# A change to a kernel

A Trainium2 kernel in raw Bass. Each change is traced through the code before it is run; then its result is given, and at the end why.

## The inputs

From the reference program:

~~~python
kernel_name = 'mk_flamingo_gated_d1_seqx_r4_45ef9e'
~~~

The reference program's inputs, by name, type and shape:

~~~text
x: float32 [4, 512, 512]
ctx_1024: float32 [4, 512, 256]
g_xattn: float32 [1]
g_ffn: float32 [1]
L0_xattn_in_proj_w: float32 [512, 256]
L0_xattn_conv_w: float32 [512, 1, 4]
L0_xattn_conv_b: float32 [512]
L0_xattn_x_proj_w: float32 [48, 512]
L0_xattn_dt_proj_w: float32 [512, 16]
L0_xattn_dt_proj_b: float32 [512]
L0_xattn_A_log: float32 [512, 16]
L0_xattn_D: float32 [512]
L0_ffn_w1: float32 [2048, 512]
L0_ffn_w2: float32 [2048, 512]
L0_ffn_w3: float32 [512, 2048]
~~~

## The kernel

This version passes the check below. Parts that the changes do not touch are left out, as marked.

~~~python
from contextlib import ExitStack
import concourse.bass as bass
from concourse import mybir
from concourse.alu_op_type import AluOpType as ALU
ACT = mybir.ActivationFunctionType
AX = mybir.AxisListType
F32 = mybir.dt.float32
BF16 = mybir.dt.bfloat16
F8 = mybir.dt.float8e4
F16 = mybir.dt.float16
P = 128
NB, L, DM = 4, 512, 512
DC = 256
NS, RANK = 16, 16
NE = DM // P
KC = DC // P
FF = 2048
KF = FF // P
NCH = FF // 512
TAPS = 4
WCOLS = DM * FF // P
GN = 2
STEPS = NS // GN
PER = NE * STEPS
ALL = NB * PER
NH = 6
LEAD = 4
MAGIC = 12582912.0
MAGIC16 = 1536.0
FRONT = {1: -1, 2: 8, 3: 17}
TOTAL = 19
SUMS = 36
PAIR = {2: 25, 3: 37, 4: 49, 5: 64, 6: 87, 7: 99}
ROWS = RANK + 2 * NS
WC = 2048
NW = 3 * WCOLS // WC
SPLIT = (2, 3)
HALF = L // 2
END = 13
SLOTS = ALL - LEAD + 1
TILE = (38, 44, 50, 56, 70, 76, 82, 88, 94, 100, 106, 112, 118, 124, 130, 136)
def tile_slot(i):
    return TILE[i]
BY_VECTOR = (14, 16, 25, 45, 49, 53, 62, 67, 68, 73, 77)
def c_by_vector(k):
    return k in BY_VECTOR
def split(k):
    return k // PER in SPLIT
class Line:
    def __init__(self, sem, book, name, step=1):
        self.sem, self.at, self.step, self.n = sem, book.setdefault(name, {}), step, 0
        self.known = bool(book.get("known"))
    def did(self, ins, mark=None):
        ins.then_inc(self.sem, self.step)
        self.n += self.step
        if mark is not None:
            self.at[mark] = self.n
    def now(self):
        return self.sem, self.n
    def of(self, mark):
        return self.sem, self.at[mark] if self.known else self.at.get(mark, self.step)
def build(nc, book, x, ctx_t, in_w, xp_w, dt_w, weights, consts, out):
    u_dram = nc.dram_tensor("u_scratch", [NB, P, NE, L], F32).ap()
    xd_dram = nc.dram_tensor("xd_scratch", [NB, ROWS, L], F32).ap()
    with ExitStack() as ctx:
        def sb(name, shape, dt=F32):
            return ctx.enter_context(nc.sbuf_tensor(name, shape, dt))
        def sem(name):
            return ctx.enter_context(nc.semaphore(name))
        def line(name):
            return Line(sem("s_" + name), book, name)
        def loads(name):
            return Line(sem("d_" + name), book, name, 16)
# ... lines 74 to 87 left out
        dbank = [ctx.enter_context(nc.psum_tensor(f"da{i}", [P, GN, L], F32)) for i in range(2)]
        bank_y, bank_a, bank_b, bank_t = [ctx.enter_context(nc.psum_tensor(f"bank_{n}", [P, 512], F32))
                                          for n in "yabt"]
        def view(of, at, *shape):
            n = 1
            for m in shape:
                n *= m
            v = of[:, at:at + n]
            if len(shape) == 2:
                v = v.rearrange("p (a b) -> p a b", a=shape[0])
            if len(shape) == 3:
                v = v.rearrange("p (a b c) -> p a b c", a=shape[0], b=shape[1])
            return v
# ... lines 101 to 132 left out
        def small(n=1):
            a = next(col)
            for _ in range(n - 1):
                next(col)
            return sm[:, a:a + n]
# ... lines 138 to 163 left out
        PV, PA, PG = line("prep_vector"), line("prep_scalar"), line("prep_pool")
        FV, FA, FP = line("front_vector"), line("front_scalar"), line("front_tensor")
        GV, GA, GP = line("softplus_vector"), line("softplus_scalar"), line("dt_proj_tensor")
        HA = line("state_scalar")
        CV = line("vector_products")
        BV, BP = line("first_products"), line("first_rows_of_b")
        ZV, ZA, ZG, ZP = line("z_vector"), line("z_scalar"), line("z_pool"), line("z_tensor")
        WV, WA, WP = line("weight_vector"), line("weight_scalar"), line("weight_tensor")
        YV, YA = line("y_vector"), line("y_scalar")
        MV, MA, MP, MG = line("mlp_vector"), line("mlp_scalar"), line("mlp_tensor"), line("mlp_pool")
# ... lines 174 to 176 left out
        def where(k):
            return k // PER, k // STEPS % NE, k % STEPS
        def where_split(k):
            r = k % PER
            return k // PER, r // 16, r // 4 % NE, 4 * (r % 4)
        def quarters(of):
            return of.rearrange("p (n t) -> p n t", n=4)
        def flat(of):
            return of.rearrange("p a b -> p (a b)")
        def u_at(b, e):
            return u_s[:, e, :] if b else u2[e]
        def in_bank(b, e):
            return bank_y if b == 1 and e == 0 else conv_bank(e)
        def conv_bank(e):
            return (bank_b, bank_a)[e % 2]
        def in_proj(pe, b, e, bank):
            for k in range(KC):
                if b == 0 and e == 0:
                    pe.wait_ge(*d_ctx0[k].of("all"))
                mm = pe.matmul(bank[:, :], ipw[:, k, e * P:(e + 1) * P], ctx_sb[b % 2][:, k, :],
                               start=(k == 0), stop=(k == KC - 1))
            FP.did(mm, ("in", b, e))
        def x_proj(pe, b, e):
            pe.wait_ge(*(FV if b else FA).of(("u", b, e)))
            if b > 1 and e == 0:
                pe.wait_ge(*FA.of(("xd", b - 1)))
                if b == NB - 1:
                    pe.wait_ge(*WV.of("mean"))
            elif b and e == 0:
                pe.wait_ge(*GV.of(("du", NE - 1)))
            mm = pe.matmul(bank_t[0:ROWS, :], xpw[:, e, :], u_at(b, e), start=(e == 0), stop=(e == NE - 1))
            if e == NE - 1:
                FP.did(mm, ("xp", b))
        def dt_bank(g):
            return (bank_a, bank_b, bank_a, bank_t)[g] if g < NE else (bank_a, bank_b)[g % 2]
        def dt_proj(pe, g):
# ... lines 213 to 220 left out
            elif g % 2 == 0:
# ... lines 222 to 227 left out
                if n > 3:
                    pe.wait_ge(*MV.of(("g", tile_before(n), NCH - 1)))
            else:
                if n == 2:
# ... lines 232 to 234 left out
                else:
                    pe.wait_ge(*MV.of(("h", tile_before(n), NCH - 1)))
            if b in SPLIT:
                h, p = g // 2 % 2, g % 2
# ... lines 239 to 247 left out
        def tile_before(n):
            return max(i for i in range(END) if tile_slot(i) < PAIR[n])
        def pair_before(i):
            for n in PAIR:
                if (tile_slot(i - 1) if i else PAIR[2]) < PAIR[n] < tile_slot(i):
                    return n
        def conv_tensor(pe, b, e):
            pe.wait_ge(*FA.of(("ev", b, e)))
            if b == 1 and e == 0:
                pe.wait_ge(*PV.of("diag_w"))
                pe.wait_ge(*GV.of(("du", 1)))
            for k in range(TAPS):
                mm = pe.matmul(conv_bank(e)[:, :], diag_w[:, e, k, :], xpad[e % 2][:, k:k + L],
                               start=(k == 0), stop=(k == TAPS - 1))
            FP.did(mm, ("conv", b, e))
        def x_dbl_scalar(act, b):
            act.wait_ge(*FP.of(("xp", b)))
            if b:
                act.wait_ge(*d_bw.of(("bw", b - 1)))
            else:
                act.wait_ge(*PG.of("ones_row"))
            FA.did(act.activation(xd[0:ROWS, :], bank_t[0:ROWS, :], ACT.Copy), ("xd", b))
        def dt_scalar(act, g):
            act.wait_ge(*GP.of(("dt", g)))
            ins = act.activation(dt2[g % 4], dt_bank(g)[:, :], ACT.Softplus)
            if g:
                GA.did(ins)
                ins = act.activation(dt_bank(g)[:, :], dt_bank(g)[:, :], ACT.Softplus)
            GA.did(ins, ("dt", g))
        def du_vector(v, g):
            v.wait_ge(*GA.of(("dt", g)))
            if g >= NE:
                v.wait_ge(*d_u[g // 2 % 2].of(g // 2))
                v.wait_ge(s_m1, m1_done(STEPS * (g - 3) - 1))
            GV.did(v.tensor_tensor(du2[g % 4], dt_bank(g)[:, :] if g else dt2[0], u2[g % 4], ALU.mult), ("du", g))
        def spread_bank(n):
            return (bank_b, bank_y, bank_a, bank_t)[n]
        def spread_tensor(pe, n):
            if n == 0:
                pe.wait_ge(*PV.of("pick"))
            if n == 1:
                pe.wait_ge(*FA.of(("ev", 1, 0)))
            if n == 2:
                pe.wait_ge(*GA.of(("dt", 0)))
            BP.did(pe.matmul(spread_bank(n)[:, :], pick[:, n, :], xd[:, :], start=True, stop=True), n)
        def first_products(v, n):
            v.wait_ge(*BP.of(n))
            if n == 0:
                v.wait_ge(*GV.of(("du", 0)))
            BV.did(v.tensor_tensor(hh[n // GN][:, n % GN, :], spread_bank(n)[:, :], du2[0], ALU.mult), n)
        def warm(pe, n, bank):
            for _ in range(n):
                pe.matmul(bank[:, :], spare[:, 0:P], spare[:, :], start=True, stop=True)
# ... lines 301 to 313 left out
        def first_front_vector(v):
            for e, k in ((0, 2), (0, 1), (0, 0), (1, 2), (1, 1), (2, 2), (1, 0), (2, 1), (3, 2), (2, 0), (3, 1), (3, 0)):
                if k == 2:
                    v.wait_ge(*FA.of(("ev", 0, e)))
                    if e == 0:
                        v.wait_ge(*PG.of("xpad"))
                else:
                    v.wait_ge(*FV.of(("tap", e, k + 1)))
                FV.did(v.scalar_tensor_tensor(out=acc0[e], in0=xpad0[e][:, k:k + L], scalar=cw[:, e, k:k + 1],
                                              in1=acc0[e], op0=ALU.mult, op1=ALU.add), ("tap", e, k))
        def front_scalar(act, b, k):
            e = (k - FRONT[b]) // 2
            if 0 <= e < NE and (k - FRONT[b]) % 2 == 0:
                act.wait_ge(*FP.of(("in", b, e)))
                if b == 1 and e < 2:
                    act.wait_ge(*PG.of("xpad"))
                FA.did(act.activation(xpad[e % 2][:, 3:3 + L], in_bank(b, e)[:, :], ACT.Copy), ("ev", b, e))
            if 0 <= e - 1 < NE and (k - FRONT[b]) % 2 == 0:
                e -= 1
                act.wait_ge(*FP.of(("conv", b, e)))
                act.activation(vbuf[e % 2], conv_bank(e)[:, :], ACT.Identity, bias=cb[:, e:e + 1])
                FA.did(act.activation(conv_bank(e)[:, :], conv_bank(e)[:, :], ACT.Tanh, bias=cb[:, e:e + 1]), ("th", b, e))
        def front_vector(v, b, k):
            e = (k - FRONT[b]) // 2 - 1
            if 0 <= e < NE and (k - FRONT[b]) % 2 == 0:
                v.wait_ge(*FA.of(("th", b, e)))
                if e % 2 == 0 and b > 1:
                    v.wait_ge(*d_uw[e // 2].of(b - 1))
                FV.did(v.scalar_tensor_tensor(out=u_s[:, e, :], in0=conv_bank(e)[:, :], scalar=1.0, in1=vbuf[e % 2],
                                              op0=ALU.add, op1=ALU.mult), ("u", b, e))
# ... lines 344 to 375 left out
        def variance_scalar(act):
            act.wait_ge(*ZV.of("rows"))
            act.wait_ge(*PV.of("consts"))
            ZA.did(act.activation(rstd_h, xmv[:, :, 1], ACT.Identity, bias=eps), "var")
        def z_scales(act, b):
            n = slice(NE * b, NE * (b + 1))
            if b == 0:
                act.wait_ge(*ZG.of("rstd"))
                act.activation(rstd_h, rstd, ACT.Copy, scale=0.5)
            for i in range(NE * b, NE * (b + 1)):
                ins = act.activation(zmr[:, i:i + 1], xmv[:, i, 0:1], ACT.Copy, scale=rstd[:, i:i + 1])
            ZA.did(ins)
            act.wait_ge(*ZA.now())
            act.activation(zbias[:, n], zmr[:, n], ACT.Copy, scale=-1.0)
            ZA.did(act.activation(zbias_h[:, n], zmr[:, n], ACT.Copy, scale=-0.5), ("scales", b))
        def z_slot(i):
            return (26, 28, 30, 31, 36, 42, 48, 54, 68, 74, 80, 86, 98, 104, 110, 117)[i]
        def z_turn_slot(i):
            b, q = i // NE, i % NE
            return z_slot(i) + (1 if b == 0 else 2)
        def z_turned_by(i):
            return i - NE if i < NE * (NB - 1) else i - NE + 1
        def z_turned_in(i):
            return i + NE if i < 2 * NE else i + NE - 1 if 2 * NE < i < 3 * NE + 1 else None
        def z_parts(i):
            b, q = i // NE, i % NE
            if b not in SPLIT:
                return [(slice(0, L), i, xin[:, q, :])]
            h, p = q // 2, q % 2
            return [(slice(HALF * j, HALF * (j + 1)), NE * b + 2 * p + j,
                     xin[:, 2 * p + j, HALF * h:HALF * (h + 1)]) for j in range(2)]
        def z_at(i):
            return xr if i < NE else gbuf[:, i % NE, :]
        def z_scalar(act, i):
# ... lines 410 to 414 left out
            else:
# ... lines 416 to 420 left out
                else:
                    act.wait_ge(*MV.of(("g", z_turned_by(i) - 1, NCH - 1)))
            act.wait_ge(*ZA.of(("scales", b)))
            for part, n, rows in z_parts(i):
                act.activation(z_at(i)[:, part], rows, ACT.Identity, bias=zbias[:, n:n + 1], scale=rstd[:, n:n + 1])
# ... lines 426 to 428 left out
        def z_vector(v, i):
            v.wait_ge(*ZA.of(("z", i)))
            ZV.did(v.scalar_tensor_tensor(out=z_at(i), in0=(bank_a if i >= NE else bank_b)[:, :], scalar=1.0,
                                          in1=z_at(i), op0=ALU.add, op1=ALU.mult), ("zz", i))
        def z_turn_tensor(pe, i):
            b, q = i // NE, i % NE
            pe.wait_ge(*ZV.of(("zz", i)))
            if i == 0:
                pe.wait_ge(*FA.of(("xd", NB - 1)))
            elif b == 0:
                pe.wait_ge(*YV.of(("p", i - 1)))
            else:
                pe.wait_ge(*MA.of(("xqT", z_turned_by(i))))
            for c in range(NE):
                mm = pe.transpose(bank_t[:, c * P:(c + 1) * P], z_at(i)[:, c * P:(c + 1) * P], ident[:, :])
            ZP.did(mm, ("zt", i))
        def z_turn_scalar(act, i):
            act.wait_ge(*ZP.of(("zt", i)))
            if i == NE:
                act.wait_ge(*WV.of("gx"))
            ZA.did(act.activation(gbuf[:, i % NE, :], bank_t[:, :], ACT.Identity, scale=gx_h), ("gT", i))
        def columns(of, q):
            return of[:, :, q * P:(q + 1) * P]
        def by_rows(of):
            return of.rearrange("p (c d) -> p c d", c=NE)
        def y_keep(act, g):
            act.wait_ge(s_sum, STEPS * (g + 1))
            YA.did(act.activation(gbuf[:, g, :], bank_y[:, :], ACT.Copy), ("y", g))
        def y_first(v, g):
            v.wait_ge(*ZP.of(("zt", g)))
            v.wait_ge(*YA.of(("y", g)))
            YV.did(v.scalar_tensor_tensor(out=bank_t[:, :], in0=bank_t[:, :], scalar=gx_h, in1=gbuf[:, g, :],
                                          op0=ALU.mult, op1=ALU.mult))
            v.wait_ge(*YV.now())
            YV.did(v.tensor_tensor(columns(x2[0], g), by_rows(bank_t[:, :]), columns(xin, g), ALU.add), ("p", g))
        def gate(v, g):
            b, q = g // NE, g % NE
            v.wait_ge(s_sum, STEPS * (g + 1))
            v.wait_ge(*ZA.of(("gT", g)))
            YV.did(v.tensor_tensor(bank_y[:, :], bank_y[:, :], gbuf[:, q, :], ALU.mult))
            if b in SPLIT:
# ... lines 470 to 483 left out
        def x_done(i):
            b = i // NE
            if b == 0:
                return YV.of(("p", NE - 1))
            return YV.of(("y", NE * b + (1 if b in SPLIT and i % NE < 2 else NE - 1)))
        def sum_slot(i):
            return (8, 8, 9, 9, 11, 12, 12, 13, 15, 16, 17, 18)[i]
        def sum_stage(i):
            return (1, 2, 0)[i % 3]
        def round_slot(i):
            return (20, 21, 23, 24, 25, 26, 28, 29, 30, 32, 33, 34)[i]
        def sign_slot(i):
            return round_slot(i) + 1
        def round_stage(i):
            return (0, 2, 0, 2, 5, 0, 3, 4, 5, 0, 3, 4)[i]
        def place_before(i):
            return (None, None, 0, 1, None, 2, None, None, 4, 5, 6, 7)[i]
        def weight_sum(act, i):
            s = stage[sum_stage(i)]
            act.wait_ge(*d_stage[sum_stage(i)].of(("sum", i)))
            WA.did(act.activation(s, s, ACT.Abs, accum_out=wsum[:, i:i + 1]), ("sum", i))
        def weight_sum_vector(v, i):
            v.wait_ge(*d_stage[sum_stage(i)].of(("sum", i)))
            WV.did(v.tensor_reduce(wsum[:, i:i + 1], stage[sum_stage(i)], AX.X, ALU.add, apply_absolute_value=True),
                   ("sum", i))
        def weight_total(pe):
            pe.wait_ge(*WA.of(("sum", NW - 2)))
            pe.wait_ge(*WV.of(("sum", NW - 1)))
            pe.wait_ge(*FA.of(("xd", NB - 2)))
            WP.did(pe.matmul(bank_t[:, 0:NW], ones[:, :], wsum, start=True, stop=True), "total")
        def column_sums(pe):
            pe.wait_ge(*WA.of(("sign", NW - 1)))
            pe.wait_ge(*YV.of(("p", NE - 1)))
            pe.wait_ge(*PV.of("ident16"))
            for f in range(KF):
                mm = pe.matmul(bank_t[0:1, :], ones16[:, :], w3q[:, f, :], start=(f == 0), stop=(f == KF - 1))
            WP.did(mm, "columns")
        def column_sums_scalar(act):
            act.wait_ge(*WP.of("columns"))
            WA.did(act.activation(w3sum, bank_t[0:1, :], ACT.Copy), "columns")
        def weight_mean(v):
            v.wait_ge(*WP.of("total"))
            WV.did(v.reduce_sum(wtot, bank_t[:, 0:NW].rearrange("p (a b) -> p a b", a=3), AX.X), "mean")
            v.wait_ge(*WV.now())
            for m in range(3):
                WV.did(v.tensor_scalar(wmean[:, m:m + 1], wtot[:, m:m + 1], 1.0 / (DM * FF), 1e-5, ALU.mult, ALU.max))
            v.wait_ge(*WV.now())
            WV.did(v.reciprocal(winv, wmean))
            WV.did(v.memset(offset, -MAGIC16), "offset")
            v.wait_ge(*PA.of("gates"))
            WV.did(v.tensor_scalar(gx_h, gates[:, 0:1], 0.5, None, ALU.mult), "gx")
            WV.did(v.tensor_scalar(m1h, wmean[:, 0:1], 0.5e-5 / 127.0, None, ALU.mult))
            WV.did(v.tensor_scalar(m1, wmean[:, 0:1], 1e-5 / 127.0, None, ALU.mult))
            WV.did(v.tensor_scalar(m2, wmean[:, 1:2], 1e-5 / 127.0, None, ALU.mult))
            WV.did(v.tensor_scalar(m12h, wmean[:, 0:1], wmean[:, 1:2], 0.5e-10 / (127.0 * 127.0), ALU.mult, ALU.mult))
            WV.did(v.tensor_scalar(g3d, wmean[:, 2:3], gates[:, 1:2], 1.0 / 127.0, ALU.mult, ALU.mult))
            v.wait_ge(*WV.now())
        def weight_round(v, i, k):
            s = stage[round_stage(i)]
            v.wait_ge(*d_stage[round_stage(i)].of(("round", i)))
            v.wait_ge(s_exp, k + 1)
            WV.did(v.scalar_tensor_tensor(out=s, in0=s, scalar=winv[:, i // 4:i // 4 + 1],
                                          in1=dbank[k % 2][:, 0, 0:1].to_broadcast([P, WC]),
                                          op0=ALU.mult, op1=ALU.add), ("round", i))
        def rounded_by_scalar(i):
            return i in (1, 7, 9, 10)
        def weight_round_scalar(act, i):
            s = stage[round_stage(i)]
            act.wait_ge(*d_stage[round_stage(i)].of(("round", i)))
            act.wait_ge(*WV.of("gx"))
            WA.did(act.activation(s, s, ACT.Identity, bias=magic, scale=winv[:, i // 4:i // 4 + 1]), ("round", i))
        def weight_sign(act, i):
            act.wait_ge(*(WA if rounded_by_scalar(i) else WV).of(("round", i)))
            if i == 4:
                act.wait_ge(*WA.of(("sign", 3)))
            if i == 8:
                for half in d_uw:
                    act.wait_ge(*half.of(NB - 1))
            c = i % 4
            WA.did(act.activation(wq[:, i // 4, c * WC:(c + 1) * WC], stage[round_stage(i)], ACT.Sign, bias=nmagic,
                                 saturate=False),
                   ("sign", i))
        def m1_done(k):
            return k - 1
        def times_b(g_, k):
            b, q, s = where(k)
            g = k // STEPS
            if k >= NH:
                g_.wait_ge(s_sum, k - NH + 1)
            if s == 0 or k == 2:
                g_.wait_ge(*GV.of(("du", g)))
            if split(k):
# ... lines 576 to 589 left out
        def exp(act, k, parts=(0, 1)):
            b, q, s = where(k)
            g = k // STEPS
            if 0 in parts:
                if k < 2:
                    act.wait_ge(*PV.of("zeros"))
                elif c_by_vector(k - 2):
                    act.wait_ge(*CV.of(k - 2))
                    if split(k - 2) and where_split(k - 2)[1] == 0:
# ... lines 599 to 605 left out
            if split(k):
                b, h, q, n = where_split(k)
                da = quarters(flat(dbank[k % 2]))
                if 0 in parts and (k % PER < 2 or h == 0 and c_by_vector(k - 2)):
                    act.activation(da[:, :, 0], zero4[:, :], ACT.Copy)
                first = 1 - h
# ... lines 612 to 623 left out
        def keep_state(act, k):
            if split(k) and where_split(k)[1] == 0:
                b, h, q, n = where_split(k)
                if c_by_vector(k):
                    act.wait_ge(*CV.of(k))
                else:
                    act.wait_ge(s_scan, k + 1)
                state = flat(dbank[k % 2] if c_by_vector(k) else hh[k % NH])
                HA.did(act.activation(hl[:, q, n:n + 4], quarters(state)[:, :, HALF - 1], ACT.Copy), k)
# ... lines 633 to 649 left out
        def c_rows(k):
            b, q, s = where(k)
            if split(k):
                b, h, q, n = where_split(k)
                return cc[:, n:n + 4, HALF * h:HALF * (h + 1)]
            return cc[:, s * GN:(s + 1) * GN, :]
        def times_c_vector(v, k):
            b, q, s = where(k)
            v.wait_ge(s_scan, k + 1)
            if not split(k) and q == 0:
                v.wait_ge(*d_cc[s].of(b))
            if split(k) and where_split(k)[1:3] == (0, 0):
# ... lines 662 to 669 left out
        def m2_done(k):
            return k + 1 - sum(c_by_vector(i) for i in range(k + 1))
# ... lines 672 to 690 left out
        def sums(pe, k):
            b, q, s = where(k)
            g = k // STEPS
            if s == 0:
                if g > NE:
                    pe.wait_ge(*YV.of(("y", g - 1)))
                elif g:
                    pe.wait_ge(*YA.of(("y", g - 1)))
                else:
                    pe.wait_ge(*PV.of("diag_d"))
                    pe.wait_ge(*BV.of(1))
                if g < NE:
                    pe.wait_ge(*FA.of(("u", 0, g)))
                else:
                    pe.wait_ge(*d_u[g // 2 % 2].of(g // 2))
                for c in range(NE):
                    d = 2 * (q % 2) + c // 2 if split(k) else q
                    mm = pe.matmul(bank_y[:, c * P:(c + 1) * P], u2[g % 4][:, c * P:(c + 1) * P], diag_d[:, d, :],
                                   start=(c == 0), stop=False, skip_group_check=True)
                mm.then_inc(s_seed, 1)
            if c_by_vector(k):
                pe.wait_ge(*CV.of(k))
            else:
                pe.wait_ge(s_m2, m2_done(k))
            first = 2 * (where_split(k)[2] % 2) if split(k) else 0
            parts = 2 if split(k) else NE
            for j in range(2 * NE // parts):
                for c in range(parts):
                    at = (j * parts + c) * P
                    mm = pe.matmul(bank_y[:, (first + c) * P:(first + c + 1) * P], flat(hh[k % NH])[:, at:at + P],
                                   ident[:, :], start=False, stop=(s == STEPS - 1 and at == 7 * P),
                                   is_transpose=True, skip_group_check=True)
            mm.then_inc(s_sum, 1)
        w1q = wq[:, 0, :].rearrange("p (k n) -> p k n", k=NE)
        w2q = wq[:, 1, :].rearrange("p (k n) -> p k n", k=NE)
        w3q = wq[:, 2, :].rearrange("p (k n) -> p k n", k=KF)
        def at_end(i):
            return i >= END
        def bank_ab(i, c):
            return (dbank[0][:, 0, :], dbank[0][:, 1, :]) if at_end(i) and c % 2 else (bank_a, bank_b)
        LAST = NB * NE - 1
        def half_words(bank):
            return bank[:, :].bitcast(F16)
        def bank_x(i):
            return bank_y if i > END else bank_t
        def bank_h(i, r):
            if i == LAST:
                return (bank_t, bank_y, dbank[1][:, 0, :], dbank[0][:, 0, :])[r]
            return dbank[1][:, 0, :] if i >= END - 1 and r else bank_t
        def h16_at(i, half):
            return h_at(i)[:, 2 * half, :].bitcast(F16)
        def hq_part(i, r):
            n = 4 if i == LAST else 8
            return n, (h_at(i)[:, r, 0:256].bitcast(F16) if i == LAST else h16_at(i, r))
        def bank_g(i):
            return dbank[1][:, 1, :] if i >= END - 1 else bank_t
        def h_at(i):
            return hbuf[i % 2]
        def turned(i):
            return tile_slot(i) + 8
        def x2_at(i):
            return x2[i // NE % 2][:, i % NE, :]
        def stats_vector(v, i):
            t = i % NE
            v.wait_ge(*x_done(i))
            MV.did(v.bn_stats(st6[:, t, :], x2_at(i)), ("st", i))
        def aggr_vector(v, i):
            t = i % NE
            v.wait_ge(*MV.of(("st", i)))
            MV.did(v.bn_aggr(mv[:, t, :], st6[:, t, :]), ("mv", i))
        def by_dma(i):
            return i < END - 1
        def center_scalar(act, i, n):
# ... lines 764 to 775 left out
        def cfac_pool(g_, i, n):
            t = i % NE
            g_.wait_ge(*MA.of(("v1", i)))
            MG.did(g_.tensor_tensor(cfac[:, t:t + n], v1[:, t:t + n], nhalf[:, 0:n], ALU.pow), ("cfac", i))
        def rows_vector(v, i, n):
            t = i % NE
            v.wait_ge(*MA.of(("xc", i)))
            MV.did(v.tensor_reduce(am[:, t:t + n], gbuf[:, t:t + n, :], AX.X, ALU.max, apply_absolute_value=True))
            v.wait_ge(*MV.now())
            MV.did(v.reciprocal(ram[:, t:t + n], am[:, t:t + n]))
# ... lines 786 to 790 left out
            for j in range(t, t + n):
                c = slice(j, j + 1)
                MV.did(v.tensor_scalar(amx[:, c], am[:, c], cfac[:, c], 1.0, ALU.mult, ALU.max), ("amx", i + j - t))
        def rows_scalar(act, i, n):
            c = slice(i % NE, i % NE + n)
            act.wait_ge(*MV.of(("amx", i + n - 1)))
            if i == 0:
                act.wait_ge(*WV.of("gx"))
            if at_end(i):
                MA.did(act.activation(sah[:, c], amx[:, c], ACT.Copy, scale=m1), ("sah", i))
                MA.did(act.activation(kk[:, c], amx[:, c], ACT.Copy, scale=m2))
            else:
                act.activation(sah[:, c], amx[:, c], ACT.Copy, scale=m1h)
                MA.did(act.activation(asq[:, c], amx[:, c], ACT.Square), ("sah", i + n - 1))
                act.wait_ge(*MA.now())
                MA.did(act.activation(kk[:, c], asq[:, c], ACT.Copy, scale=m12h))
            act.wait_ge(*MA.now())
            MA.did(act.activation(k2[:, c], kk[:, c], ACT.Square, scale=FF ** -0.5), ("k2", i + n - 1))
        def rows_by(i):
            return i if i >= END - 1 else max(first + n - 1 for first, n, _ in TURNS if first <= i)
        def xr_scalar(act, i):
            b, t = i // NE, i % NE
            act.wait_ge(*MV.of(("cs", i)))
            MA.did(act.activation(xr16, gbuf[:, t, :], ACT.Identity, bias=magic16, scale=cs[:, t:t + 1]), ("xr", i))
        def xt_tensor(pe, i):
            pe.wait_ge(*MA.of(("xr", i)))
            if i == END + 1:
                pe.wait_ge(*x_done(i))
            elif i > END:
                pe.wait_ge(*MA.of(("xqT", i - 1)))
            elif i == 0:
                pe.wait_ge(*WA.of("columns"))
            elif i == NE:
                pe.wait_ge(*MV.of(("out", i - 1)))
            elif i == 1 or i == NE + 1:
                pe.wait_ge(*ZA.of(("gT", z_turned_in(i - 1))))
            else:
                pe.wait_ge(*MV.of(("out", i - 2)))
            for k in range(NE):
                mm = pe.transpose(half_words(bank_x(i))[:, k * P:(k + 1) * P], xr16[:, k * P:(k + 1) * P], ident16[:, :])
            MP.did(mm, ("xT", i))
        def xqt_scalar(act, i):
            act.wait_ge(*MP.of(("xT", i)))
            MA.did(act.activation(xqT[i % 2].rearrange("p a b -> p (a b)"), half_words(bank_x(i))[:, 0:512], ACT.Identity,
                                  bias=nmagic16), ("xqT", i))
        def chunk_before(i, c):
            if i == END and c == 1:
                return (-1, 0)
            if at_end(i):
                return (i, c - 2) if c >= 2 else (i - 1, c + 2) if i > END else (i - 1, NCH - 1)
            return (i, c - 1) if c else (i - 1, NCH - 1)
        def a_tensor(pe, i, c):
            a, before = bank_ab(i, c)[0], chunk_before(i, c)
            if c == 0:
                pe.wait_ge(*MA.of(("xqT", i)))
                if i == 0:
                    pe.wait_ge(*WA.of(("sign", 7)))
                if z_turned_in(i) is not None:
                    pe.wait_ge(*ZV.of(("zz", z_turned_in(i))))
                if i <= END and pair_before(i) is not None:
                    pe.wait_ge(*GV.of(("du", 2 * pair_before(i) + 1)))
            if i == END and c == 1:
                pe.wait_ge(s_scan, ALL - 1)
            if before[0] >= 0 and at_end(before[0]):
                pe.wait_ge(*MA.of(("th", *before)))
            elif before[0] >= 0:
                pe.wait_ge(*MV.of(("g", *before)))
            for k in range(NE):
                mm = pe.matmul(a[:, :], xqT[i % 2][:, k, :], w1q[:, k, c * 512:(c + 1) * 512],
                               start=(k == 0), stop=(k == NE - 1))
            MP.did(mm, ("a", i, c))
        def b_tensor(pe, i, c):
            b_, before = bank_ab(i, c)[1], chunk_before(i, c)
            if before[0] >= 0:
                pe.wait_ge(*MV.of(("h", *before)))
            for k in range(NE):
                mm = pe.matmul(b_[:, :], xqT[i % 2][:, k, :], w2q[:, k, c * 512:(c + 1) * 512],
                               start=(k == 0), stop=(k == NE - 1))
            MP.did(mm, ("b", i, c))
        def ab_tensor(pe, i, c):
            a_tensor(pe, i, c)
            b_tensor(pe, i, c)
        def tanh_scalar(act, i, c):
            act.wait_ge(*MP.of(("a", i, c)))
            if at_end(i if c >= 2 else i - 1):
                act.wait_ge(*MV.of(("h", i, c - 2) if c >= 2 else ("h", i - 1, c + 2)))
            MA.did(act.activation(th[c % 2], bank_ab(i, c)[0][:, :], ACT.Silu if at_end(i) else ACT.Tanh,
                                  scale=sah[:, i % NE:i % NE + 1]), ("th", i, c))
        def gated_vector(v, i, c):
            a, b_ = bank_ab(i, c)
            v.wait_ge(*MA.of(("th", i, c)))
            if not at_end(i):
                MV.did(v.scalar_tensor_tensor(out=th[c % 2], in0=th[c % 2], scalar=1.0, in1=a[:, :],
                                              op0=ALU.add, op1=ALU.mult), ("g", i, c))
                v.wait_ge(*MV.now())
            v.wait_ge(*MP.of(("b", i, c)))
            if i == 0 and c == 0:
                v.wait_ge(*WA.of(("sign", 10)))
            MV.did(v.tensor_tensor(h_at(i)[:, c, :], th[c % 2], b_[:, :], ALU.mult), ("h", i, c))
        def square_scalar(act, i, c):
            act.wait_ge(*MV.of(("h", i, c)))
            MA.did(act.activation(view(room, 4096, 1024), h_at(i)[:, c - 1:c + 1, :].rearrange("p a b -> p (a b)"),
                                  ACT.Square, accum_out=ssq[:, c // 2:c // 2 + 1]), ("sq", i, c))
            act.wait_ge(*MA.now())
            if c == 1:
                act.wait_ge(*MA.of(("k2", rows_by(i))))
            mean_square(act, i, c // 2, c == 3)
        def mean_square(act, i, j, last):
            t = i % NE
            MA.did(act.activation(ssv[:, j:j + 1], ssq[:, j:j + 1], ACT.Identity, scale=k2[:, t:t + 1],
                                  bias=ssv[:, j - 1:j] if j else eps6), ("v2", i) if last else None)
        def end_part(i, c):
            return h_at(i)[:, 0:2, :].rearrange("p a b -> p (a b)") if c == 1 else h_at(i)[:, c, :]
        def square_end(act, i, c):
            act.wait_ge(*MV.of(("h", i, c)))
            if i > END:
                act.wait_ge(*MA.of(("sq", i - 1, c)))
            else:
                act.wait_ge(s_sum, ALL - LEAD)
            nobody = flat(hh[2]) if c == 1 else hh[3][:, c - 2, :]
            MA.did(act.activation(nobody, end_part(i, c), ACT.Square, accum_out=ssq[:, c - 1:c]), ("sq", i, c))
            act.wait_ge(*MA.now())
            mean_square(act, i, c - 1, c == 3)
        def peak_end(v, i, c):
            v.wait_ge(*MV.of(("h", i, c)))
            MV.did(v.tensor_reduce(amh[:, c - 1:c], end_part(i, c), AX.X, ALU.max, apply_absolute_value=True),
                   ("peak", i, c))
        def peak_vector(v, i, half):
            v.wait_ge(*MV.of(("h", i, 2 * half + 1)))
            MV.did(v.tensor_reduce(amh[:, half:half + 1], h_at(i)[:, 2 * half:2 * half + 2, :].rearrange(
                "p a b -> p (a b)"), AX.X, ALU.max, apply_absolute_value=True), ("peak", i, half))
        def v2_at(i):
            return ssv[:, 2:3] if at_end(i) else ssv[:, 1:2]
        def scales_vector(v, i, part):
            t = i % NE
            if part == 0:
                v.wait_ge(*MV.of(("peak", i, NCH - 1 if at_end(i) else 1)))
                if at_end(i):
                    MV.did(v.tensor_scalar(am1, amh[:, 0:1], amh[:, 1:2], amh[:, 2:3], ALU.max, ALU.max))
                else:
                    MV.did(v.tensor_scalar(am1, amh[:, 0:1], amh[:, 1:2], None, ALU.max))
                v.wait_ge(*MV.now())
                MV.did(v.reciprocal(ram1, am1))
            if part == 1:
# ... lines 935 to 939 left out
                MV.did(v.tensor_scalar(csh, ram1, 127.0, rk_most, ALU.mult, ALU.min), ("csh", i))
                MV.did(v.tensor_scalar(fin[i % 2], rk_am, 1e-5, g3d, ALU.max, ALU.mult), ("fin", i))
                v.wait_ge(*MV.now())
        def hq_scalar(act, i, half):
            if half == 0:
                act.wait_ge(*MV.of(("csh", i)))
            h = h_at(i)[:, 2 * half:2 * half + 2, :].rearrange("p a b -> p (a b)")
            MA.did(act.activation(h16_at(i, half), h, ACT.Identity, bias=magic16, scale=csh), ("hq", i, half))
        def rh_pool(g_, i):
            g_.wait_ge(*MA.of(("v2", i)))
            MG.did(g_.tensor_tensor(rh, v2_at(i), nhalf[:, 0:1], ALU.pow), ("rh", i))
        def hq_pool(g_, i, half):
            if half == 0 or i == END - 1:
                g_.wait_ge(*MV.of(("csh", i)))
            h = h_at(i)[:, 2 * half:2 * half + 2, :].rearrange("p a b -> p (a b)")
            MG.did(g_.tensor_scalar(h16_at(i, half), h, csh, MAGIC16, ALU.mult, ALU.add), ("hq", i, half))
        def hq_last(eng, line, i, c):
            eng.wait_ge(*MV.of(("csh", i)))
            h, to = h_at(i)[:, c, :], hq_part(i, c)[1]
            if c < 2:
                line.did(eng.activation(to, h, ACT.Identity, bias=magic16, scale=csh), ("hq", i, c))
            else:
                line.did(eng.tensor_scalar(to, h, csh, MAGIC16, ALU.mult, ALU.add), ("hq", i, c))
        def turn_by_dma(sp, i):
            for r in range(2):
                sp.wait_ge(*MA.of(("hq", i, r)))
                if r == 0 and i:
                    sp.wait_ge(*MP.of(("o", i - 1)))
                d_turn[r].did(sp.dma_start_transpose(hqT16[:, 8 * r:8 * r + 8, :], h16_at(i, r)), ("hqT", i, r))
        def ht_tensor(pe, i, r):
            if i == LAST:
                pe.wait_ge(*(MA if r < 2 else MG).of(("hq", i, r)))
                if r == 0:
                    pe.wait_ge(*turned_by(i - 1, 0).of(("hqT", i - 1, 0)))
                elif r == 1:
                    pe.wait_ge(*MA.of(("xqT", i)))
                elif r == 2:
                    pe.wait_ge(*turned_by(i - 1, 1).of(("hqT", i - 1, 1)))
                else:
                    pe.wait_ge(*MA.of(("th", i, 3)))
            else:
                pe.wait_ge(*(MG if at_end(i) or r else MA).of(("hq", i, r)))
                if i >= END:
                    pe.wait_ge(*turned_by(i - 1, r).of(("hqT", i - 1, r)))
                elif r:
                    pe.wait_ge(s_scan, ALL)
                else:
                    pe.wait_ge(*MA.of(("xqT", i + 1)))
            n, rows = hq_part(i, r)
            for j in range(n):
                mm = pe.transpose(half_words(bank_h(i, r))[:, j * P:(j + 1) * P], rows[:, j * P:(j + 1) * P], ident16[:, :])
            MP.did(mm, ("hT", i, r))
        def turned_by(i, r):
            return MV if (i, r) in ((END - 1, 1), (LAST - 1, 1), (LAST, 2), (LAST, 3)) else MA
        def hqt_part(i, r):
            n = hq_part(i, r)[0]
            return (hqT[:, n * r:n * (r + 1), :].rearrange("p a b -> p (a b)"),
                    half_words(bank_h(i, r))[:, 0:n * P])
        def hqt_scalar(act, i, r):
            act.wait_ge(*MP.of(("hT", i, r)))
            if r == 0 and i:
                act.wait_ge(*MP.of(("o", i - 1)))
            to, rows = hqt_part(i, r)
            MA.did(act.activation(to, rows, ACT.Identity, bias=nmagic16), ("hqT", i, r))
        def hqt_vector(v, i, r):
            v.wait_ge(*MP.of(("hT", i, r)))
            v.wait_ge(*MP.of(("o", i - 1)))
            to, rows = hqt_part(i, r)
            MV.did(v.tensor_scalar(to, rows, -MAGIC16, None, ALU.add), ("hqT", i, r))
        def out_tensor(pe, i, groups=range(NCH)):
            if i >= END and 0 in groups:
                pe.wait_ge(*MV.of(("out", i - 1)))
            if by_dma(i) and 0 in groups:
                pe.wait_ge(*ZA.of(("gT", max(j for j in range(NE, 4 * NE) if z_turn_slot(j) < turned(i) + 2))))
                if tile_slot(i + 1) - 1 < turned(i) + 2:
                    pe.wait_ge(*MA.of(("xqT", i + 1)))
                pe.wait_ge(*WV.of("offset"))
                pe.matmul(bank_g(i)[:, :], offset, w3sum, start=True, stop=False)
            for g in groups:
                if by_dma(i):
                    pe.wait_ge(*d_turn[g // 2].of(("hqT", i, g // 2)))
                elif i == LAST:
                    pe.wait_ge(*turned_by(i, g).of(("hqT", i, g)))
                elif g % 2 == 0:
                    pe.wait_ge(*turned_by(i, g // 2).of(("hqT", i, g // 2)))
                for f in range(4 * g, 4 * g + 4):
                    mm = pe.matmul(bank_g(i)[:, :], (hqT16 if by_dma(i) else hqT)[:, f, :], w3q[:, f, :],
                                   start=(f == 0 and not by_dma(i)), stop=(f == KF - 1))
            if g == NCH - 1:
                MP.did(mm, ("o", i))
        def out_vector(v, i):
            t = i % NE
            v.wait_ge(*MP.of(("o", i)))
            MV.did(v.scalar_tensor_tensor(out=x2_at(i), in0=bank_g(i)[:, :], scalar=fin[i % 2], in1=x2_at(i),
                                          op0=ALU.mult, op1=ALU.add), ("out", i))
        TILES = range(NB * NE)
        TURNS = [(0, NE, PER), (NE, NE, 2 * PER), (2 * NE, 2, 2 * PER + 16), (2 * NE + 2, 2, 3 * PER),
                 (3 * NE, 2, 3 * PER + 16)]
        def x_rows(b):
            return x[b].rearrange("(e p) f -> p e f", p=P)
        with nc.Block() as block:
            @block.sync
            def _(sp):
                def load_stage(n, src, mark):
                    d_stage[n].did(sp.dma_start(stage[n], src), mark)
                def load_x_rows(n, b):
                    d_stage[n].did(sp.dma_start(stage[n].rearrange("p (e f) -> p e f", e=NE), x_rows(b)), ("x", b))
                def weight_part(i):
                    return weights[i // 4][:, (i % 4) * WC:(i % 4 + 1) * WC]
                def load_u(n):
# ... lines 1050 to 1061 left out
                def load_dt_rows(b):
                    sp.wait_ge(*GP.of(("dt", NE * b - 1)))
                    sp.wait_ge(*d_bw.of(("bw", b)))
                    d_dt.did(sp.dma_start(xdt[0:ROWS, :], xd_dram[b]), b)
                def last_use(b, s):
                    return PER * b + (PER - 4 + s // 2 if b in SPLIT else PER - STEPS + s)
                def load_bb(b, s):
                    if b:
                        sp.wait_ge(s_m1, m1_done(last_use(b - 1, s)))
                    rows = xd_dram[b, RANK + s * GN:RANK + (s + 1) * GN, :]
                    d_bb[s].did(sp.dma_start(bb[:, s * GN:(s + 1) * GN, :],
                                             rows.unsqueeze(0).to_broadcast([P, GN, L])), b)
                def load_cc(b, s):
                    if b:
                        if c_by_vector(last_use(b - 1, s)):
                            sp.wait_ge(*CV.of(last_use(b - 1, s)))
                        else:
                            sp.wait_ge(s_m2, m2_done(last_use(b - 1, s)))
                    rows = xd_dram[b, RANK + NS + s * GN:RANK + NS + (s + 1) * GN, :]
                    d_cc[s].did(sp.dma_start(cc[:, s * GN:(s + 1) * GN, :],
                                             rows.unsqueeze(0).to_broadcast([P, GN, L])), b)
                def store_xd(b):
                    sp.wait_ge(*FA.of(("xd", b)))
                    d_bw.did(sp.dma_start(xd_dram[b], xd[0:ROWS, :]), ("bw", b))
                def store_u(b, half):
                    part = slice(2 * half, 2 * half + 2)
                    sp.wait_ge(*FV.of(("u", b, 2 * half + 1)))
                    d_uw[half].did(sp.dma_start(u_dram[b, :, part, :], u_s[:, part, :]), b)
                def load_ctx(b):
                    if b > 1:
                        sp.wait_ge(*FP.of(("in", b - 2, NE - 1)))
                    d_ctx[b % 2].did(sp.dma_start(ctx_sb[b % 2], ctx_t[b]), b)
                def store_out(i):
                    sp.wait_ge(*MV.of(("out", i)))
                    d_out[i % NE].did(sp.dma_start(out.rearrange("b (e p) f -> (b e) p f", p=P)[i], x2_at(i)), i)
# ... lines 1097 to 1117 left out
                for k in range(SLOTS):
                    for b in (1, 2, 3):
# ... lines 1120 to 1124 left out
                        if k == FRONT[b] + 10:
                            store_xd(b)
                        if k == max(FRONT[b] + 12, PAIR[2 * b - 1] + 3 if b > 1 else 0):
                            load_dt_rows(b)
                    for n in PAIR:
                        if k == 16 * n - 20:
                            load_u(n)
                    for i in range(NW):
                        if k == ((4, 5, 7)[i] if i < 3 else sum_slot(i - 3) + 1):
                            if i < 3:
                                sp.wait_ge(*ZV.of(("rows", 4 * i + 7)))
                            elif (i - 3) % 2:
                                sp.wait_ge(*WV.of(("sum", i - 3)))
                            else:
                                sp.wait_ge(*WA.of(("sum", i - 3)))
                            load_stage(sum_stage(i), weight_part(i), ("sum", i))
                        before = place_before(i)
                        if k == (sum_slot(11 - i) + 1 if i < 2 else FRONT[NB - 1] + 6 if i == 4 else FRONT[NB - 1] + 1 + i if 5 < i < 8
                                 else sign_slot(before) + 1):
                            if i == 0:
                                sp.wait_ge(*WV.of(("sum", NW - 1)))
                            elif i == 1:
                                sp.wait_ge(*WA.of(("sum", NW - 2)))
                            elif i == 4:
                                sp.wait_ge(*FP.of(("in", NB - 1, NE - 1)))
                            elif i == 6:
                                sp.wait_ge(*FP.of(("conv", NB - 1, NE - 1)))
                            elif i == 7:
                                sp.wait_ge(*FV.of(("u", NB - 1, NE - 1)))
                            else:
                                sp.wait_ge(*WA.of(("sign", before)))
                            load_stage(round_stage(i), weight_part(i), ("round", i))
                    for b in range(1, NB):
# ... lines 1158 to 1175 left out
            def _(g_):
# ... lines 1177 to 1190 left out
                for k in range(0, 38):
                    for first, n, done in TURNS:
                        if k == done + 4:
                            cfac_pool(g_, first, n)
                    if k < ALL and not c_by_vector(k):
                        times_c(g_, k)
                    if k + LEAD < ALL:
                        times_b(g_, k + LEAD)
                    if k == 10:
                        g_.wait_ge(*ZA.of("var"))
                        g_.wait_ge(*PV.of("consts"))
                        ZG.did(g_.tensor_tensor(rstd, rstd_h, nhalf, ALU.pow), "rstd")
                for k in range(38, 80):
                    if k < ALL and not c_by_vector(k):
                        times_c(g_, k)
                    for i in range(END):
# ... lines 1207 to 1213 left out
                for k in range(80, SLOTS):
                    for i in range(END):
                        if k == tile_slot(i) + 7:
                            rh_pool(g_, i)
                    if k < ALL and not c_by_vector(k):
                        times_c(g_, k)
                    for first, n, done in TURNS:
# ... lines 1221 to 1241 left out
            def _(act):
# ... lines 1243 to 1306 left out
                for k in range(38, 80):
                    for i in range(END):
                        c = k - tile_slot(i) - 1
                        if 0 <= c < NCH:
                            tanh_scalar(act, i, c)
                    if k + LEAD - 2 < ALL:
# ... lines 1313 to 1771 left out
def kernel(**inputs):
# ... lines 1773 to 1775 left out
    def blocks(a, n):
        return np.ascontiguousarray(a.reshape(n, P, -1).transpose(1, 0, 2).reshape(P, -1))
# ... lines 1778 to 1796 left out
    for known in (False, True):
        book["known"] = known
        nc = bacc.Bacc("TRN2", target_bir_lowering=False, num_devices=1)
        args = [nc.dram_tensor(n, list(a.shape), F32, kind="ExternalInput").ap() for n, a in arrays.items()]
        out = nc.dram_tensor("out", [NB, L, DM], F32, kind="ExternalOutput").ap()
# ... lines 1802 to 1805 left out
~~~

## The check

Each version is built for the chip and then run in the instruction-level simulator with its race detector on. The run must end, and the outputs must be finite and agree with the reference within bounds. A version can fail by a data race, a semaphore race, a deadlock, NaN or inf, wrong values, a read of memory that it has not written, or a refusal by the build. The simulator fills memory that was never written with NaN and refuses most reads of bytes that still belong to an earlier tile.

## Change 1, to the kernel above

~~~diff
--- before.py
+++ after.py
@@ -727,6 +727,8 @@
         def at_end(i):
             return i >= END
         def bank_ab(i, c):
+            if by_dma(i) and c % 2:
+                return bank_t, bank_b
             return (dbank[0][:, 0, :], dbank[0][:, 1, :]) if at_end(i) and c % 2 else (bank_a, bank_b)
         LAST = NB * NE - 1
         def half_words(bank):
@@ -839,8 +841,15 @@
             if at_end(i):
                 return (i, c - 2) if c >= 2 else (i - 1, c + 2) if i > END else (i - 1, NCH - 1)
             return (i, c - 1) if c else (i - 1, NCH - 1)
+        def a_before(i, c):
+            if by_dma(i):
+                return (i, c - 2) if c >= 2 else (i - 1, 2) if c == 0 else None
+            return chunk_before(i, c)
         def a_tensor(pe, i, c):
-            a, before = bank_ab(i, c)[0], chunk_before(i, c)
+            a, before = bank_ab(i, c)[0], a_before(i, c)
+            if by_dma(i) and c == 1:
+                j = max(j for j in range(NE, 4 * NE) if z_turn_slot(j) < tile_slot(i) + 1)
+                pe.wait_ge(*ZA.of(("gT", j)))
             if c == 0:
                 pe.wait_ge(*MA.of(("xqT", i)))
                 if i == 0:
@@ -851,9 +860,9 @@
                     pe.wait_ge(*GV.of(("du", 2 * pair_before(i) + 1)))
             if i == END and c == 1:
                 pe.wait_ge(s_scan, ALL - 1)
-            if before[0] >= 0 and at_end(before[0]):
+            if before is not None and before[0] >= 0 and at_end(before[0]):
                 pe.wait_ge(*MA.of(("th", *before)))
-            elif before[0] >= 0:
+            elif before is not None and before[0] >= 0:
                 pe.wait_ge(*MV.of(("g", *before)))
             for k in range(NE):
                 mm = pe.matmul(a[:, :], xqT[i % 2][:, k, :], w1q[:, k, c * 512:(c + 1) * 512],
@@ -872,7 +881,7 @@
             b_tensor(pe, i, c)
         def tanh_scalar(act, i, c):
             act.wait_ge(*MP.of(("a", i, c)))
-            if at_end(i if c >= 2 else i - 1):
+            if c >= 2 or i:
                 act.wait_ge(*MV.of(("h", i, c - 2) if c >= 2 else ("h", i - 1, c + 2)))
             MA.did(act.activation(th[c % 2], bank_ab(i, c)[0][:, :], ACT.Silu if at_end(i) else ACT.Tanh,
                                   scale=sah[:, i % NE:i % NE + 1]), ("th", i, c))
@@ -1013,6 +1022,8 @@
                 pe.wait_ge(*ZA.of(("gT", max(j for j in range(NE, 4 * NE) if z_turn_slot(j) < turned(i) + 2))))
                 if tile_slot(i + 1) - 1 < turned(i) + 2:
                     pe.wait_ge(*MA.of(("xqT", i + 1)))
+                    if by_dma(i + 1):
+                        pe.wait_ge(*MV.of(("g", i + 1, NCH - 1)))
                 pe.wait_ge(*WV.of("offset"))
                 pe.matmul(bank_g(i)[:, :], offset, w3sum, start=True, stop=False)
             for g in groups:
~~~

### Trace

1. Hunks in order.
- `bank_ab`: for `by_dma(i)` (i < END-1 = 12) and odd c, the a operand moves from `bank_a` to `bank_t`. The b operand stays in `bank_b`.
- `a_before` is new. For tiles 0 to 11 it gives c=0: (i-1,2); c=1: None; c=2: (i,0); c=3: (i,1).
- `a_tensor`: at c=1 it waits on `("gT", j)`, and it handles None.
- `tanh_scalar`: waits on h two chunks back whenever c >= 2 or i > 0.
- `out_tensor`: waits on `("g", i+1, 3)` if tile i+1's xT comes earlier on the queue and that tile is a DMA tile.

2. Operand legality: `bank_t` is a `[P, 512]` F32 PSUM tensor like `bank_a`, so a 512-column matmul fits one 2 KiB bank. `start=(k == 0)` opens the group. ScalarE and VectorE may read PSUM, and `gated_vector` takes one PSUM tensor input in each instruction. No memory is added.

3. Can `bank_a` be overwritten early? Chunk 2 waits on g(i,0) and chunk 0 on g(i-1,2), the last readers of `bank_a` within the tiles. For tile 0 the pair is (-1,2), which is skipped. A z row in `bank_a` is closed by `pe.wait_ge(*ZV.of(("zz", z_turned_in(i))))` at c=0. Tile 12 is not a DMA tile, and its `chunk_before(12,0)` = (11,3) has a higher MV count than g(11,2). These are covered.

4. `th[c % 2]` was formerly protected because a(i,c) waited on g(i,c-1), which VectorE issues after h(i,c-2). That chain is now gone. The new wait supplies it: tile 1 waits on h(0,2) and h(0,3) for c=0 and 1, and on h(1,0) and h(1,1) for c=2 and 3. Tile 0's first two chunks have no earlier tile. For END the added h(12,2) and h(12,3) lie in the past.

5. Before a(i,1) writes `bank_t`, xT(i) may still be in it. Chunk 0 waited on `("xqT", i)`, its reader. A z turn may be there as well:
- z_turn_slot for z tiles 4 to 15 is 38, 44, 50, 56, 70, 76, 82, 88, 100, 106, 112, 119.
- Tile 0 (slot 38) takes j=4, tile 4 (70) takes j=8, tile 8 (94) takes j=11, and tile 11 (112) takes j=14.
- Each is the latest turn up to the tile's own slot, and its reader gT is awaited. That the turn precedes chunk 1 on the queue is in left-out lines.

Chunk 3 waits on g(i,1), the last reader of chunk 1.

6. After a(i,3), who writes `bank_t` next, and does it wait for g(i,3)? `gated_vector` reads `a[:, :]` in its g instruction, so `bank_t` is busy until g(i,3) ends. The middle case is tile 1 at slot 44, with chunk 3 at about slot 47. out(0) is at turned(0)+2 = 48. The test 43 < 48 holds, so out(0) waits on g(1,3). xT(2) then waits on out(0). Tiles 2 and 3 follow the same way: out(1) at 54 awaits g(2,3), and out(2) at 60 awaits g(3,3). That protects xT(3) and xT(4); xT(4) also waits on out(3).

7. The first trip differs. Tile 0 is at slot 38, with chunk 3 at about slot 41. The slot test in `out_tensor` places xT(1) at 44-1 = 43, before out(0) at 48. So no `out_tensor` stands between a(0,3) and xT(1), and the new g wait does not come into play. The waits of xT(1) are `pe.wait_ge(*MA.of(("xr", i)))` and, under `i == 1 or i == NE + 1`, `ZA.of(("gT", z_turned_in(i - 1)))`, which is gT(4). That gT(4) was already awaited by a(0,1), so it says nothing about chunk 3.

8. Could xr(1) carry the order? `xr_scalar` waits on cs(1). TURNS starts with (0, 4, 32), so its rows are prepared as a group of four, before the tile's chunks; cs(1) implies nothing about g(0,3). If xr(1) is issued after tanh(0,3), its count covers the ScalarE read, but the VectorE read by g comes after tanh. Only a preceding `square_scalar(0,3)`, which waits on h(0,3), would carry g on ScalarE. That order is in left-out lines.

9. Do neighbouring TensorE waits carry it? b(0,3) waits on h(0,2) only. The waits that used to cover g(0,3), in a(1,0), and h(0,3), in b(1,0), both belong to chunks of tile 1, after xT(1). `sums` waits through s_m2 on GpSimd products that follow a scan; whether that scan comes after g(0,3) on VectorE is again in left-out lines. No printed wait closes the place.

10. The last DMA trips are clear. out(10) at 116 waits on g(11,3) and xT(12) at 117 waits on out(10). out(11) skips the g wait rightly, since tile 12 keeps `bank_a`. The gap at tile 4 repeats the first trip: out(3) is at 66, before a(4,3) at about 73, and xT(5) at 75 waits only on xr(5) and gT(8). It does not wait for g(4,3).

11. Can the wait added to out(i) close a cycle? g(i+1,3) needs a(i+1,3), which is earlier on TensorE, and tanh. A cycle would close if `out_vector(i)` came before g(i+1,3) on VectorE; that order is in left-out lines, so nothing printed shows one.

12. Weighing: steps 7 and 10 leave a TensorE write of `bank_t` against a VectorE read of the same bank, at xT(1) and xT(5), with no printed wait. The Trainium skill's PSUM page says two engines in one bank and quadrant at once raise a collision and can return wrong data, so the write has to wait for the read. An indirect chain through left-out lines might still order them, which keeps a pass possible. The forecast is a data race, first met at xT(1) against g(0,3).

Verdict before the run: it fails with a data race (chance of passing: 40 in 100).

### Result

The version failed with a data race.

~~~text
PsumBankConflict: PSUM bank conflict (core 0): PE WRITE(bank_t) and the earlier DVE READ(bank_t) both use PSUM bank 7, partitions 0-31, and nothing orders them: the earlier instruction is DVE instruction #227 and engine PE is only synchronized with DVE instructions through #226.
Prior Instruction I-5874 : DVE TensorScalarPtr wait:S[s_mlp_scalar]>=14 out=[dt.float32@room_set+4608:[[6912, 128], [1, 512]]] in=[dt.float32@room_set+4608:[[6912, 128], [1, 512]], 1, dt.float32@bank_t_set:[[512, 128], [1, 512]]] op0=AluOpType.add reverse0=False op1=AluOpType.mult reverse1=False apply_transpose=False is_tensor_scalar_addr=False is_scalar_tensor_tensor=True is_tensor_tensor_scan=False negate_second_output=False  update:S[s_mlp_vector]++1
Current Instruction I-3311 :  PE Matmult wait:S[s_z_scalar]>=11 out=[dt.float16@bank_t_set:[[1024, 128], [1, 128]]] in=[dt.float16@ident16_set:[[128, 128], [1, 128]], dt.float16@room_set+12288:[[13824, 128], [1, 128]]] start_tensor_calc=True stop_tensor_calc=True is_transpose=True tile_size=(128, 128) tile_position=(0, 0) 
~~~

## Trying a fix

Step 7 found this fault. Current instruction I-3311, with `s_z_scalar`>=11, is a transpose of xT(1); prior instruction I-5874, DVE #227, is g(0,3) reading `bank_t`. PE is synchronized only through #226. Step 10's xT(5) against g(4,3) uses the same branch of `xt_tensor`.

~~~diff
--- before.py
+++ after.py
@@ -827,4 +827,5 @@
             elif i == 1 or i == NE + 1:
                 pe.wait_ge(*ZA.of(("gT", z_turned_in(i - 1))))
+                pe.wait_ge(*MV.of(("g", i - 1, NCH - 1)))
             else:
                 pe.wait_ge(*MV.of(("out", i - 2)))
~~~

The wait puts g(0,3) before xT(1) and g(4,3) before xT(5), and each g already follows its tanh, so both readers of `bank_t` are closed. Later z turns follow through xqT. The printed tanh slots put tanh(0,3) at 42, before xT(1) at 43, so a cycle is unlikely. The main risk is an order in left-out lines, around the z turns or the added wait in `out_tensor`, that the first conflict hid. Chance of passing: 80 in 100.

The patched version passed the check.

The run confirms that the added wait clears the reported conflict and closes no cycle in the simulator. It does not test tile 5's half alone, and the patched version was not run on a chip. The patch cures the fault: g(0,3) and g(4,3) now end before xT(1) and xT(5) write `bank_t`. Those transposes, and what stands behind them in TensorE's queue, now wait for those reads; the move to `bank_t` stays whole.

## Why change 1 failed

The rule is bank-level order: accesses by two engines to the same PSUM bank and quadrant must be ordered, directly or through a chain. Here the transpose has to come after the read. The Trainium skill's PSUM page says that such an overlap raises `PSUM_COLLISION` and that colliding reads mostly get wrong data, so a chip run would be exposed to harm (not run). Before the change these chunks lay in `bank_a`, so g never read `bank_t`.

The trace in hindsight. Step 7 decided it, and step 9 is borne out: no wait of TensorE, direct or through another engine, reaches that g. Which instruction #226 is, h(0,2) or a later one such as a scan, the message does not print.

Steps 5, 8, 9 and 11 rested partly on left-out lines. The result settles step 8's doubt: no ScalarE chain carries g to this xT. Step 8 was wrong that only `square_scalar(0,3)` could carry g on ScalarE: `z_scalar` has a printed wait on `("g", z_turned_by(i) - 1, NCH - 1)`, which for z row 5 names g(0,3), though the condition on that branch is in left-out lines. The patched version's pass shows no cycle from the `out_tensor` wait of step 11. Step 10's second gap, xT(5), recounts as stated and is closed in the patched version, because the branch also covers `i == NE + 1`.

To carry over. When chunks move into a PSUM bank that other steps also use, list the next writer of that bank for every tile, and check that each branch of its waits covers the last new reader. A wait placed at a later writer does not protect an earlier one.
